# A change to a kernel

A Trainium2 kernel in raw Bass. Each change is traced through the code before it is run; then its result is given, and at the end why.

## The inputs

From the reference program:

~~~python
kernel_name = 'mk_gnn_resnorm_d2_gnn_r8_e627a1'
~~~

The reference program's inputs, by name, type and shape:

~~~text
x: float32 [6250, 64]
src: int32 [206250]
dst: int32 [206250]
edge_attr_64: float32 [206250, 64]
edge_type_4: int32 [206250]
L0_gnn_W1_w: float32 [64, 64]
L0_gnn_W1_b: float32 [64]
L0_gnn_W2_w: float32 [64, 64]
L0_gnn_W2_b: float32 [64]
L0_gnn_W_att_w: float32 [64, 64]
L0_gnn_W_att_b: float32 [64]
L0_gnn_a: float32 [128, 1]
L1_gnn_W_fc: float32 [64, 64]
L1_gnn_W_fcr: float32 [64, 64]
L1_gnn_loop_W: float32 [64, 64]
~~~

## The kernel

This version passes the check below. Parts that the changes do not touch are left out, as marked.

~~~python
import concourse.bass as bass
from concourse import mybir
from contextlib import ExitStack
P = 128
D = 64
N = 6250
E = 206250
TPC = 4
CH = TPC * P
NCH = -(-E // (2 * CH))
HT = NCH * TPC
HALF = HT * P
T = 2 * HT
SPC = 2 * TPC
NT = -(-N // P)
# ... lines 16 to 21 stand in the diff
BIG = float(2.0 ** 100)
NW = 32
META = 12
UNROLL = 8
# ... lines 26 to 28 left out
AIDED = [k for k in range(2 * NZ - 1, NCH - 2, NZ)]
# ... lines 30 to 67 left out
def gnn_kernel(nc, x, src, dst, edge_attr, edge_type, W1, b1, W2, b2, Watt, batt, a, Wfc, Wfcr, loopW, out):
    f32, i32, u32, bf16 = mybir.dt.float32, mybir.dt.int32, mybir.dt.uint32, mybir.dt.bfloat16
    ALU, ACT, AX = mybir.AluOpType, mybir.ActivationFunctionType, mybir.AxisListType
    ds = bass.ds
# ... lines 72 to 74 left out
    sdd = nc.dram_tensor("sdd", (NPAD,), f32).ap()
    ctx = ExitStack()
    with ctx:
        def sb(name, shape, dt=f32):
            return ctx.enter_context(nc.sbuf_tensor(name, shape, dt))
        def sem(name):
            return ctx.enter_context(nc.semaphore(name))
        srcT = sb("srcT", [P, T], u32)
        relT = sb("relT", [P, T])
        biasT = sb("biasT", [P, T], bf16)
# ... lines 85 to 91 stand in the diff
        hl = hh[:, 1, :].rearrange("p (t c) -> p t c", c=D)
        xtb = hh[:, :, :].rearrange("p a b -> p (a b)")[:, 0:NT * XW].rearrange("p (t c) -> p t c", c=XW)
        ident = sb("ident", [P, P])
        pick = sb("pick", [P, 2, P])
        iota = sb("iota", [P, P])
        iota_i = sb("iota_i", [P, P], i32)
        ones = sb("ones", [1, P])
        tiny = sb("tiny", [P, 1])
        zero = sb("zero", [P, 1])
        W1b = sb("W1b", [D + 1, D + 1])
        b2b = sb("b2b", [P, D])
# ... lines 103 to 112 left out
        bndM = sb("bndM", [P, 2])
        cont = sb("cont", [P, 1], bf16)
        join = sb("join", [P, 8])
# ... lines 116 to 132 left out
        M = [carve(CH) for _ in range(2)]
# ... lines 134 to 150 left out
        merged = [carve(GT * P) for _ in range(2)]
# ... lines 152 to 167 left out
        Y = carve1(CH)
        V = [carve1(SPC * P).rearrange("p (s c) -> p s c", c=P) for _ in range(2)]
        assert at1[0] <= ACCW
        x1T = big[:, 2 * CH:2 * CH + NG * PAIRS * P]
        at[0] = 0
        reach2 = carve(2 * NCH)[0:1, :].rearrange("p (h k) -> p h k", h=2)
        drow = carve(HT * 2 + 1, i32)
        negs = carve(HT * 2, bf16)
        rows_dst = carve(BLK * P, i32).rearrange("p (b j) -> p b j", j=P)
        rowf = carve(BLK * P).rearrange("p (b j) -> p b j", j=P)
        dT = carve(T)
# ... lines 179 to 185 stand in the diff
        node_sum = sb("node_sum", [P, 2, NT])
        sd_nodes = sb("sd_nodes", [P, NT])
        ps = ctx.enter_context(nc.psum_tensor("ps", [P, 8 * 512], f32))
        def bank(i, a=0, b=512):
            return ps[:, i * 512 + a:i * 512 + b]
        ohn = [bank(3, i * SPC * NW, (i + 1) * SPC * NW).rearrange("p (s w) -> p s w", w=NW) for i in range(4)]
        s_const = sem("const_ready")
        s_clear = sem("totals_cleared")
        s_w = sem("weights_loaded")
# ... lines 195 to 197 left out
        s_x = sem("x_loaded")
# ... lines 199 to 221 left out
        s_xtd = sem("xtab_stored")
        s_dve = sem("dve_chain")
        layers = []
# ... lines 225 to 232 stand in the diff
        for L in range(2):
            layers.append({n: sem(f"{n}{L}") for n in both_layers + own[L]})
        s_sdst_edge = sem("sdst_of_edges")
        s_score = sem("scores_ready")
        s_score_spread = sem("scores_spread")
        s_score_turned = sem("scores_turned")
# ... lines 239 to 254 left out
        s_root = sem("root_plus_bias")
        NCONST = 22
        s_apart = sem("apart")
        def apart(eng):
            eng.sem_inc(s_apart, 1)
# ... lines 260 to 264 left out
        def chunk_meta(eng, k, count):
            _, got = nc.values_load_multi_w_load_instructions(
                meta[0:1, ds(k * META, count)], engines=[eng.engine], min_val=0, max_val=N,
                skip_runtime_bounds_check_because="dst values, N for padding, or a difference of two")
# ... lines 269 to 272 left out
        def _(sp):
            def tiles_of(rows_, arr, done):
                whole = E // P // P * P
                nb, rest = whole // P, E // P - whole
                sp.dma_start(rows_[:, 0:nb, :], arr[0:whole * P].rearrange("(b q j) -> q b j", q=P, j=P)).then_inc(done, 16)
                sp.dma_start(rows_[0:rest, nb, :],
                             arr[whole * P:(whole + rest) * P].rearrange("(q j) -> q j", j=P)).then_inc(done, 16)
                sp.dma_start(rows_[rest:rest + 1, nb, 0:E % P],
                             arr[(whole + rest) * P:E].rearrange("(q j) -> q j", q=1)).then_inc(done, 16)
# ... lines 282 to 285 left out
            for lo, hi in ((0, full // 16 * 16), (full // 16 * 16, full)):
                sp.dma_start(xp[lo:hi, :, :], x[lo * NT:hi * NT, :].rearrange("(p t) c -> p t c", t=NT)).then_inc(s_xp, 16)
            sp.dma_start(xp[full:full + 1, 0:N - full * NT, :],
                         x[full * NT:N, :].rearrange("(p t) c -> p t c", p=1)).then_inc(s_xp, 16)
# ... lines 290 to 292 left out
            for i, lo in enumerate(range(0, NT, XG)):
# ... lines 294 to 296 left out
                sp.dma_start(xtab.rearrange("(p t) c -> p t c", p=P)[:, lo:hi, :], xtb[:, lo:hi, :]).then_inc(s_xtd, 16)
# ... lines 298 to 315 left out
            sp.dma_start(sdst[:, 0:NPAD], sdd.rearrange("(o n) -> o n", o=1).to_broadcast([P, NPAD])).then_inc(s_sdl, 16)
# ... lines 317 to 319 left out
            sp.dma_start(cont[:, :], negd[HALF:HALF + 1].rearrange("(a b) -> a b", b=1).to_broadcast([P, 1])).then_inc(s_cont, 16)
            def list_rows(L, i):
                first = HALF + AIDED[0] * CH + 3 * P
                sp.dma_start(src_row[:, :],
                             src[ds(i * (NZ * CH) + first, P)].rearrange("(a e) -> a e", a=1)).then_inc(L["row_list"], 16)
            def fetch_rows(L, tab, w, i):
                sp.wait_ge(L["row_list"], i * 16 + 16)
                for half, done in enumerate(("rows_low", "rows_high")):
                    if not isinstance(i, int):
                        sp.wait_ge(L["rows_kept"], 2 * i + half - 1)
                    apart(sp)
                    for lo in range(half * HW, (half + 1) * HW, 8):
                        _, at_ = nc.values_load_multi_w_load_instructions(
                            src_row[0:1, lo:lo + 8], engines=[sp.engine], min_val=0, max_val=N - 1,
                            skip_runtime_bounds_check_because="src holds node numbers")
                        for p in range(8):
                            sp.dma_start(landed[lo + p:lo + p + 1, 0:w], tab[ds(at_[p], 1), :]).then_inc(L[done], 16)
# ... lines 337 to 342 left out
            sp.wait_ge(s_xtd, 32)
            help_gather(layers[0], xtab, XW)
            with sp.Fori(0, NG) as g:
                sp.wait_ge(layers[0]["h_ready"], g + 1)
                sp.dma_start(htab[ds(g * (GT * P), GT * P), :].rearrange("(t p) c -> p t c", p=P),
                             hs[:, ds(g * GT, GT), :]).then_inc(layers[0]["h_stored"], 16)
            sp.wait_ge(layers[0]["h_stored"], 16 * NG)
            help_gather(layers[1], htab, D)
            for g in range(NG):
                sp.wait_ge(layers[1]["rows_done"], g + 1)
                full = min(GT, (N - g * GT * P) // P)
                sp.dma_start(out[g * GT * P:(g * GT + full) * P, :].rearrange("(t p) c -> p t c", p=P),
                             hs[:, g * GT:g * GT + full, :]).then_inc(s_out, 16)
            rest = N % P
            sp.dma_start(out[N - rest:N, :], hs[0:rest, NT - 1, :]).then_inc(s_out, 16)
            sp.wait_ge(s_out, 16 * (NG + 1))
        @block.gpsimd
        def _(g):
# ... lines 361 to 365 left out
            g.memset(ident[:, :], 0.0).then_inc(s_const, 1)
# ... lines 367 to 369 left out
            g.iota(iota_i[:, :], pattern=[[1, P]], base=0, channel_multiplier=0).then_inc(s_const, 1)
# ... lines 371 to 375 left out
            def gather(L, first, last, tab, zz, w, freed):
                for k in range(first, last):
                    if k >= NZ:
                        g.wait_ge(freed, k - NZ + 1)
                    for s in whole_slots(k // UNROLL, k)[:SPC - aided(k)]:
                        rows_ = min(E - (HALF + k * CH + s // 2 * P), P) if s % 2 else P
                        g.indirect_dma_start(zz[k % NZ][0:rows_, s, 0:w], None, tab[:, :],
                                             bass.IndirectOffsetOnAxis(ap=srcT[0:rows_, k * SPC + s:k * SPC + s + 1], axis=0)
                                             ).then_inc(L[f"z_loaded_{k % NZ}"], 16)
            g.wait_ge(s_srcT, 1)
# ... lines 386 to 412 stand in the diff
            for t in range(NG + 2):
                q, f = t - 1, t - 2
                if t < NG:
# ... lines 416 to 426 stand in the diff
        @block.scalar
        def _(act):
            for view, w in ((wAtt[:, 0:D], Watt), (wa[:, 0:1], a[0:D, :]), (wa[:, 1:2], a[D:2 * D, :]),
                            (wAtt[:, D:D + 1], batt.rearrange("(o i) -> o i", i=1))):
                act.dma_start(view, w).then_inc(s_watt, 16)
            for view, w in ((wW1, W1), (wW2[:, 0:D], W2), (wW2[:, D:P], W2), (wWfc[:, 0:D], Wfc), (wWfc[:, D:P], Wfc),
                            (wWfcr[:, 0:D], Wfcr), (wWfcr[:, D:P], Wfcr), (loopS[:, :], loopW),
                            (b2b[:, :], b2.rearrange("(i o) -> i o", i=1).to_broadcast([P, D]))):
                act.dma_start(view, w).then_inc(s_w, 16)
            act.wait_ge(s_const, NCONST)
            act.dma_start(W1b[D:D + 1, 0:D], b1.rearrange("(i o) -> i o", i=1)).then_inc(s_w, 16)
            act.wait_ge(s_xp, 48)
            for lo in range(0, NT, XG):
                hi = min(lo + XG, NT)
                act.activation(xtb[:, lo:hi, 0:D], xp[:, lo:hi, :], ACT.Copy).then_inc(s_xpart, 1)
# ... lines 442 to 450 stand in the diff
                    act.wait_ge(L["fac_product"], k + 1)
                    if late(m, n4):
                        act.wait_ge(L["acc_done"], (k - 3) * SPC)
                    act.activation(fac[:, 2 * s4:2 * s4 + 2], bank(7, 0, 2), ACT.Exp,
                                   scale=-1.0).then_inc(L["fac_ready"], 1)
            def load_flags(L, m, u, lag):
                k, s4, n4, _, _ = lagged(m, u, lag)
                if live(m, k):
                    if late(m, n4):
                        act.wait_ge(L["max_done"], k - 3)
                    for h in range(2):
                        part = negd[ds(h * HALF + k * CH, CH)].rearrange("(a e) -> a e", a=1)
                        act.dma_start(neg[s4][h * D:(h + 1) * D, 0:CH], part.to_broadcast([D, CH])).then_inc(L[f"neg_loaded_{s4}"], 16)
# ... lines 464 to 478 left out
            def keep_rows(L, m, u, zz, w, freed):
                for lag, half, done in ((-2, 0, "rows_low"), (1, 1, "rows_high")):
                    k, _, _, _, _ = lagged(m, u, lag)
                    if (u - lag) % NZ == NZ - 1 and (not isinstance(m, int) or aided(k)):
                        i = m - 1 if half == 0 else m - 2
                        act.wait_ge(L[done], (i + 1) * (16 * HW))
                        act.wait_ge(freed, k - NZ + 1)
                        act.activation(zz[NZ - 1][half * HW:(half + 1) * HW, SPC - 1, 0:w], landed[half * HW:(half + 1) * HW, 0:w],
                                       ACT.Copy).then_inc(L["rows_kept"], 1)
            def step0(m, u):
# ... lines 489 to 491 left out
                if live(m, k):
                    act.wait_ge(s_exponent, k + 1)
                    if late(m, n2):
                        act.wait_ge(L["onehot_ready"], (k - 1) * SPC)
                    act.activation(pe_[:, s2 * SPC:(s2 + 1) * SPC], pd[:, s2 * SPC:(s2 + 1) * SPC], ACT.Exp).then_inc(s_exp, 1)
                k, s4, _, _, _ = lagged(m, u, 2)
                if live(m, k):
# ... lines 499 to 501 left out
                    act.activation(eb.rearrange("p (s c) -> p s c", c=D),
                                   es[:, s4 * SPC:(s4 + 1) * SPC].unsqueeze(2).to_broadcast([P, SPC, D]),
                                   ACT.Copy).then_inc(s_score_spread, 1)
                exp_fac(L, m, u, 3)
                load_flags(L, m, u, 0)
            act.wait_ge(s_tab, 1)
            run_steps(act, 6, step0)
# ... lines 509 to 514 stand in the diff
                    act.wait_ge(L["var_ready"], t - 1)
                act.activation(square[t % 2], ybuf[t % 2], ACT.Square).then_inc(L["squared"], 1)
                act.wait_ge(L["var_ready"], t + 1)
# ... lines 518 to 523 stand in the diff
                    act.wait_ge(L["prodT"], t + 1)
# ... lines 525 to 530 stand in the diff
                    act.wait_ge(L["h_product"], r + 1)
                    act.activation(hs[:, r * GT:(r + 1) * GT, :], v3(bank(6 + r % 2, 0, GT * D)), ACT.Copy).then_inc(L["h_ready"], 1)
                if 0 <= q < NG:
                    act.wait_ge(L["x1T"], q + 1)
                    act.activation(x1T[:, q * PAIRS * P:(q + 1) * PAIRS * P], bank(3, 0, PAIRS * P), ACT.Copy).then_inc(L["x1Ts"], 1)
                    act.activation(xs[:, q * GT:(q + 1) * GT, :], v3(x1b[q % 2])[:, 0:GT, :], ACT.Copy).then_inc(L["x1_kept"], 1)
# ... lines 537 to 546 stand in the diff
                k, _, _, s2, n2 = lagged(m, u, 3)
                if live(m, k):
                    act.wait_ge(s_exp_by_edge, k + 1)
                    if late(m, n2):
                        act.wait_ge(L["sum_done"], k - 1)
                    act.activation(V[s2][:, :, D:P], bank(4).rearrange("p (s c) -> p s c", c=D), ACT.Copy).then_inc(s_exp_out, 1)
                k, _, _, s2, n2 = lagged(m, u, 0)
                if live(m, k):
# ... lines 555 to 557 left out
                    act.activation(edT[s2], bank(0), ACT.Copy).then_inc(s_edge_out, 1)
# ... lines 559 to 566 left out
            act.wait_ge(s_sdst_edge, NCH * SPC)
            load_edges(0, 0, 0)
            load_edges(0, 1, 0)
# ... lines 570 to 575 stand in the diff
                    if t >= 2:
# ... lines 577 to 582 stand in the diff
        def _(pe):
            pe.wait_ge(s_const, NCONST)
            def rows_transposed(n):
                pe.wait_ge(s_rowf, n)
                for b in range(BLK):
                    q = min(P, T - b * P)
                    last = pe.transpose(ps[:, b * P:b * P + q], rowf[0:q, b, :], ident[0:q, 0:q])
                last.then_inc(s_rowT, 1)
            pe.wait_ge(s_watt, 16 * 4)
            pe.matmul(bank(7, 0, D + 1), wa[:, 0:1].to_broadcast([D, P]), wAtt, start=True, stop=True)
            pe.matmul(bank(7, D + 1, 2 * D + 2), wa[:, 1:2].to_broadcast([D, P]), wAtt, start=True, stop=True).then_inc(s_vsp, 1)
            rows_transposed(1)
            pe.wait_ge(s_w, 16 * 10)
# ... lines 596 to 601 stand in the diff
            pe.wait_ge(s_wS, 1)
            pe.wait_ge(s_dT, 1)
            for b in range(-(-T // 512)):
                w = min(512, T - b * 512)
                last = pe.matmul(bank(4 + b, 0, w), ones[0:1, :], dT[0:1, b * 512:b * 512 + w], start=True, stop=True)
            last.then_inc(s_bc, 1)
            rows_transposed(3)
            def fac_products(L, m, u, lag):
                k, _, _, s2, n2 = lagged(m, u, lag)
                if live(m, k):
                    pe.wait_ge(L["drop_ready"], k + 1)
                    if late(m, k):
                        pe.wait_ge(L["fac_ready"], k)
# ... lines 615 to 622 stand in the diff
                        pe.wait_ge(L["acc_done"], k * SPC)
                    b = ring(m, u, lag)[0] if slots == NZ else s2
                    apart(pe)
                    reach, = chunk_meta(pe, k, 1)
                    with pe.If(reach < NW):
                        for s in range(SPC):
                            last = pe.matmul(bank(5 + s % 2, 0, NW)[0:rows_, :], lhs[b][:, s, 0:rows_],
                                             oh[s2][:, s, 0:NW], start=s < 2, stop=s >= SPC - 2)
                        last.then_inc(L["sum_done"], 1)
                    with pe.Else():
# ... lines 633 to 635 left out
                        last.then_inc(L["sum_done"], 1)
            def step0(m, u):
# ... lines 638 to 640 left out
                if live(m, k):
# ... lines 642 to 644 left out
                    for i in range(TPC):
                        last = pe.matmul(bank(s2, i * P, (i + 1) * P), eb[:, i * P:(i + 1) * P], ident[:, :], start=True, stop=True)
                    last.then_inc(s_score_turned, 1)
                k, _, _, s2, _ = lagged(m, u, 3)
                if live(m, k):
# ... lines 650 to 652 left out
                    for i in range(TPC):
                        last = pe.matmul(bank(2, 2 * i, 2 * i + 2), M[s2][:, i * P:(i + 1) * P],
                                         ident[:, 0:P:D], start=True, stop=True)
                    last.then_inc(s_max_turned, 1)
# ... lines 657 to 676 stand in the diff
                    last = pe.matmul(bank(t % 2, i * (D + 1), (i + 1) * (D + 1)), merged[t % 2][0:D + 1, i * P:(i + 1) * P], W1b[:, :],
                                     start=True, stop=True)
                last.then_inc(L["n_product"], 1)
            def x1_products(q, use, weights, done):
# ... lines 681 to 683 left out
                last.then_inc(L[done], 1)
            n_products(0)
            n_products(1)
            for t in range(NG + 2):
# ... lines 688 to 700 left out
                if t < NG:
                    pe.wait_ge(L["prodTs"], t + 1)
                    if t >= 2:
                        pe.wait_ge(L["centred"], t - 1)
# ... lines 705 to 716 left out
            for q in range(NG):
                if q < 2:
                    pe.wait_ge(L["h_ready"], NG + q - 1)
# ... lines 720 to 757 left out
                    for i in range(TPC):
                        last = pe.matmul(bank(2, i * P, (i + 1) * P), edT[s2][:, i * P:(i + 1) * P], WRd[:, :], start=True, stop=True)
                    last.then_inc(s_eh_by_edge, 1)
# ... lines 761 to 775 stand in the diff
            chain = Chain(dve, s_dve)
            dve.memset(xp[96:P, N % NT:NT, :], 0.0).then_inc(s_xpad, 1)
            dve.memset(sdst[:, NPAD:ACCW], 0.0)
            dve.wait_ge(s_rsrc, 48)
            chain(dve.tensor_copy(rowf, rows_src))
            dve.sem_inc(s_rowf, 1)
# ... lines 782 to 784 left out
            chain(dve.tensor_scalar(v_const[:, :], vsd[:, :, D], 0.125, None, ALU.mult))
# ... lines 786 to 797 left out
            dve.sem_inc(s_srcT, 1)
# ... lines 799 to 802 left out
            for t in range(0, NT, XG):
# ... lines 804 to 806 left out
                dve.tensor_scalar(xtb[:, t:t + n, D + 1], node_sum[:, 0, t:t + n], 0.125, v_const[:, 0:1],
                                  ALU.mult, ALU.add).then_inc(s_xtb, 1)
            dve.sem_inc(s_sdn, 1)
# ... lines 810 to 817 left out
            dve.sem_inc(s_wS, 1)
            dve.wait_ge(s_rdst, 48)
            chain(dve.tensor_copy(rowf, rows_dst))
            dve.sem_inc(s_rowf, 1)
            dve.wait_ge(s_rowT, 2)
            chain(dve.tensor_copy(dT, ps[:, 0:T]))
            dve.sem_inc(s_dT, 1)
            dve.wait_ge(s_rtype, 48)
            chain(dve.tensor_copy(rowf, rows_src))
            dve.sem_inc(s_rowf, 1)
# ... lines 828 to 830 left out
            dve.sem_inc(s_negs, 1)
            dve.wait_ge(s_bc, 1)
            for h in range(2):
                base = ps[:, 4 * 512 + h * HT:4 * 512 + (h + 1) * HT]
                dve.tensor_tensor(halves(relT)[h], dT[:, h * HT:(h + 1) * HT], base, ALU.subtract)
                chain(dve.tensor_tensor(halves(relC)[h].rearrange("p (k i) -> p k i", i=TPC),
                                        dT[:, h * HT:(h + 1) * HT].rearrange("p (k i) -> p k i", i=TPC),
                                        base[:, ::TPC].unsqueeze(2).to_broadcast([P, NCH, TPC]), ALU.subtract))
                if h == 1:
                    chain(dve.tensor_copy(join[:, 0:1], base[:, 0:1]))
                    chain(dve.tensor_scalar(bnd[:, :], base[:, ::TPC], join[:, 0:1], -BIG, ALU.not_equal, ALU.mult))
                row = dT[0:1, h * HT:(h + 1) * HT].rearrange("p (k i) -> p k i", i=TPC)
                dve.tensor_copy(metas[:, :, 1:1 + SPC].rearrange("p k (i h) -> p h k i", h=2)[:, h, :, :], row)
                nxt = dT[0:1, (h + 1) * HT - (NCH - 1) * TPC:(h + 1) * HT:TPC] if h else dT[0:1, TPC:HT + 1:TPC]
                n_next = NCH - h
# ... lines 846 to 860 stand in the diff
                else:
                    dve.wait_ge(L[f"z_loaded_{z8}"], n8 * (16 * (SPC - 1)) + 16 * SPC)
                    if late(m, n8):
                        dve.wait_ge(L["rows_kept"], 2 * n8)
            def scans(L, m, u, lag, scores, forward):
                k, s4, n4, s2, n2 = lagged(m, u, lag)
                dve.wait_ge(L[f"neg_loaded_{s4}"], (n4 + 1) * 32)
                prev = -BIG if isinstance(k, int) and k == 0 else M[1 - s2][:, CH - 1:CH]
                if late(m, k - 1):
                    dve.wait_ge(L["bnd_done"], k)
                dve.tensor_tensor_scan(forward, neg[s4][:, 0:CH], scores, prev, ALU.add, ALU.max).then_inc(L["fwd_done"], 1)
                dve.wait_ge(L["fwd_done"], k + 1)
                dve.tensor_tensor_scan(M[s2][:, ::-1], neg[s4][:, CH:0:-1], forward[:, ::-1], -BIG,
                                       ALU.add, ALU.max).then_inc(L["max_done"], 1)
# ... lines 875 to 877 left out
                if isinstance(k, int) and k == 0:
                    dve.memset(drop[:, 0:1], 0.0).then_inc(L["drop_ready"], 1)
                else:
# ... lines 881 to 908 stand in the diff
                        if s < 2:
                            dve.scalar_tensor_tensor(win, win, fac[0:rows_, 2 * s4 + h:2 * s4 + h + 1], new,
                                                     ALU.mult, ALU.add).then_inc(L["acc_done"], 1)
                        else:
                            dve.tensor_tensor(win, win, new, ALU.add).then_inc(L["acc_done"], 1)
            def step0(m, u):
                L = layers[0]
                add_windows(L, m, u, 6, D + 1)
                k, s4, _, s2, _ = lagged(m, u, 1)
                if live(m, k):
                    if late(m, k - 3):
                        dve.wait_ge(layers[0]["onehot_ready"], (k - 3) * SPC)
# ... lines 921 to 923 left out
                    with dve.If(reach < NW):
                        dve.tensor_tensor(ohn[s4], iota[:, 0:NW].unsqueeze(1).to_broadcast([P, SPC, NW]),
                                          table(relC, k).unsqueeze(2).to_broadcast([P, SPC, NW]), ALU.is_equal).then_inc(s_sdst_edge, 1)
                        dve.wait_ge(s_sdst_edge, k * SPC + 1)
                        both = junk.rearrange("p (i h w) -> p h i w", h=2, w=NW)
                        for h in range(2):
                            dve.tensor_tensor(both[:, h, :, :], ohn[s4].rearrange("p (i h) w -> p h i w", h=2)[:, h, :, :],
                                              sdst[:, ds(first[h], NW)].unsqueeze(1).to_broadcast([P, TPC, NW]), ALU.mult).then_inc(s_sdst_edge, 1)
                        dve.wait_ge(s_sdst_edge, k * SPC + 3)
                        dve.tensor_reduce(mine, junk.rearrange("p (s w) -> p s w", w=NW), AX.X, ALU.add).then_inc(s_sdst_edge, SPC - 3)
                    with dve.Else():
                        at_ = chunk_meta(dve, k, 1 + SPC)[1:]
# ... lines 936 to 944 left out
                if live(m, k):
                    rows_landed(L, m, k, z8, n8)
                    dve.wait_ge(s_sdst_edge, (k + 1) * SPC)
                    if isinstance(k, int) and k < NZ:
# ... lines 949 to 951 left out
                        dve.tensor_tensor(ts[:, sl], us[:, sl], ss_row, ALU.add).then_inc(s_score_part, 1)
                    else:
                        dve.tensor_tensor(ts[:, sl], us[:, sl], z0[z8][:, :, D + 1], ALU.add).then_inc(s_score_part, 1)
                    dve.wait_ge(s_score_part, 2 * k + 1)
                    dve.tensor_tensor(ubb[:, sl], ts[:, sl], table(biasT, k), ALU.add).then_inc(s_score_part, 1)
# ... lines 957 to 959 left out
                    dve.scalar_tensor_tensor(es[:, s4 * SPC:(s4 + 1) * SPC], ubb[:, sl], 0.2, ubb[:, sl], ALU.mult, ALU.max).then_inc(s_score, 1)
                k, s4, _, s2, n2 = lagged(m, u, 4)
                if live(m, k):
# ... lines 963 to 965 left out
                    dve.tensor_tensor(pd[:, s2 * SPC:(s2 + 1) * SPC], es[:, s4 * SPC:(s4 + 1) * SPC], bank(2, 0, SPC),
                                      ALU.subtract).then_inc(s_exponent, 1)
# ... lines 968 to 974 left out
                if live(m, k):
                    dve.wait_ge(s_exp, k + 1)
                    if late(m, n2):
                        dve.wait_ge(L["sum_done"], k - 1)
                    apart(dve)
                    reach, = chunk_meta(dve, k, 1)
                    with dve.If(reach < NW):
                        dve.tensor_tensor(oh[s2][:, :, 0:NW], ohn[s4], pe_[:, s2 * SPC:(s2 + 1) * SPC].unsqueeze(2).to_broadcast([P, SPC, NW]),
                                          ALU.mult).then_inc(L["onehot_ready"], SPC)
                    with dve.Else():
                        for s in range(SPC):
                            dve.tensor_scalar(oh[s2][:, s, :], iota[:, :], relT[:, ds(k * SPC + s, 1)],
# ... lines 987 to 1011 stand in the diff
                return dve.tensor_scalar(sm, sm, 1.0 / D, None, ALU.mult)
# ... lines 1013 to 1018 stand in the diff
                dve.wait_ge(L["squared"], t + 1)
                chain(dve.tensor_reduce(sm[:, 2 * GT:3 * GT], v3(square[t % 2]), AX.X, ALU.add))
                dve.tensor_scalar(sm[:, 3 * GT:4 * GT], sm[:, 2 * GT:3 * GT], 1.0 / D, 1e-5, ALU.mult, ALU.add).then_inc(L["var_ready"], 1)
            def reciprocal_root(L, t):
                root = small[t % 2][:, 4 * GT:5 * GT]
                dve.wait_ge(L["std_ready"], t + 1)
                return dve.reciprocal(root, root)
# ... lines 1026 to 1032 stand in the diff
            for b in prod + x1b:
                last = dve.memset(b[:, GT * D:PAIRS * P], 0.0)
            chain(last)
            def neighbours(t):
                dve.wait_ge(L["n_product"], t + 1)
# ... lines 1038 to 1040 left out
                chain(dve.tensor_scalar(rden, nb[:, :, D], 1e-9, None, ALU.add))
                chain(dve.reciprocal(rden, rden))
                if t >= 2:
                    dve.wait_ge(L["sum_ready"], t - 1)
# ... lines 1045 to 1047 left out
                dve.tensor_tensor(v3(prod[t % 2])[:, 0:GT, :], v3(share[t % 2]), xs[:, t * GT:(t + 1) * GT, :],
                                  ALU.mult).then_inc(L["xn_ready"], 1)
            neighbours(0)
            neighbours(1)
            for q in range(NG):
                y = ybuf[q % 2]
                dve.wait_ge(L["w2_product"], q + 1)
                dve.wait_ge(L["sum_ready"], q + 1)
# ... lines 1056 to 1064 left out
                scale(L, chain, q, v3(x1b[q % 2])[:, 0:GT, :]).then_inc(L["x1_ready"], 1)
# ... lines 1066 to 1071 left out
            dve.sem_inc(L["layer_done"], 1)
            def step1(m, u):
# ... lines 1074 to 1076 left out
                if live(m, k):
# ... lines 1078 to 1081 left out
                    dve.tensor_tensor(Xs, bank(1), M[s2], ALU.subtract).then_inc(s_below_max, 1)
                k, _, _, s2, n2 = lagged(m, u, 3)
                z8, n8 = ring(m, u, 3)
                if live(m, k):
                    if late(m, n2):
                        dve.wait_ge(L["sum_done"], k - 1)
                    apart(dve)
                    reach, = chunk_meta(dve, k, 1)
                    with dve.If(reach < NW):
                        dve.tensor_tensor(oh[s2][:, :, 0:NW], iota[:, 0:NW].unsqueeze(1).to_broadcast([P, SPC, NW]),
                                          table(relC, k).unsqueeze(2).to_broadcast([P, SPC, NW]), ALU.is_equal
                                          ).then_inc(L["onehot_ready"], SPC)
                    with dve.Else():
                        for s in range(SPC):
                            dve.tensor_scalar(oh[s2][:, s, :], iota[:, :], relT[:, ds(k * SPC + s, 1)], None,
                                              ALU.is_equal).then_inc(L["onehot_ready"], 1)
# ... lines 1098 to 1101 left out
                    dve.tensor_tensor(Y, bank(2), z[z8][:, 0:SPC * D], ALU.add).then_inc(s_sum_h_eh, 1)
                    dve.wait_ge(s_exp_out, k + 1)
                    dve.wait_ge(s_sum_h_eh, k + 1)
                    dve.tensor_tensor(V[s2][:, :, 0:D], bank(4).rearrange("p (s c) -> p s c", c=D), Y.rearrange("p (s c) -> p s c", c=D),
                                      ALU.mult).then_inc(s_values, 1)
            run_steps(dve, 5, step1)
            L = layers[1]
            chain = Chain(dve, L["dve_epi"])
            join_halves(L, P, chain)
            for t in range(NG + 2):
                q, f = t - 1, t - 2
                if t < NG:
                    dve.wait_ge(L["den_out"], t + 1)
                    nb = ps[:, t % 2 * 1024:t % 2 * 1024 + GT * P].rearrange("p (t c) -> p t c", c=P)
                    cell = v3(share[t % 2])
                    chain(dve.reciprocal(cell, cell))
                if f >= 0:
# ... lines 1119 to 1133 stand in the diff
def kernel(**inputs):
    import numpy as _np
    import concourse.bacc as _bacc
# ... lines 1137 to 1151 left out
~~~

## The check

Each version is built for the chip and then run in the instruction-level simulator with its race detector on. The run must end, and the outputs must be finite and agree with the reference within bounds. A version can fail by a data race, a semaphore race, a deadlock, NaN or inf, wrong values, a read of memory that it has not written, or a refusal by the build. The simulator fills memory that was never written with NaN and refuses most reads of bytes that still belong to an earlier tile.

## Change 1, to the kernel above

~~~diff
--- before.py
+++ after.py
@@ -16,6 +16,7 @@
 NPAD = NT * P
 ACCW = NPAD + P
 GT = 7
+SHIFT = GT * P
 NG = NT // GT
 PAIRS = -(-GT // 2)
 XW = D + 2
@@ -85,7 +86,8 @@
         relC = sb("relC", [P, T], bf16)
         meta = sb("meta", [1, NCH * META], i32)
         bnd = sb("bnd", [P, NCH])
-        acc = [sb("accA", [P, ACCW]), sb("accB", [P, ACCW])]
+        acc = sb("acc", [P, ACCW + 2 * SHIFT])
+        group_at = sb("group_at", [1, NG], i32)
         xs = sb("xs", [P, NT, D])
         hh = sb("hh", [P, 2, NT * D])
         hs = hh[:, 0, :].rearrange("p (t c) -> p t c", c=D)
@@ -179,7 +181,7 @@
         rows_src = hh[:, :, :].rearrange("p a b -> p (a b)")[:, NT * XW:NT * XW + BLK * P].bitcast(i32).rearrange(
             "p (b j) -> p b j", j=P)
         XG = 25
-        xv = acc[0][:, 0:XG * D].rearrange("p (t c) -> p t c", c=D)
+        xv = acc[:, 0:XG * D].rearrange("p (t c) -> p t c", c=D)
         xvd = big[:, NT * D:2 * NT * D].rearrange("p (t c) -> p t c", c=D)
         vsd = sb("vsd", [P, 2, D + 1])
         v_const = sb("v_const", [P, 2])
@@ -225,8 +227,8 @@
         both_layers = (
             *(f"neg_loaded_{i}" for i in range(4)), *(f"z_loaded_{i}" for i in range(NZ)),
             "fwd_done", "max_done", "drop_ready", "bnd_done", "fac_product", "fac_ready",
-            "onehot_ready", "sum_done", "acc_done", "merged_0", "merged", "n_product", "sum_ready", "rows_done",
-            "dve_epi", "centred", "squared", "var_ready", "std_ready", "join_product", "join_done", "join_ready", "join_exp", "rows_low", "rows_high", "rows_kept", "row_list")
+            "onehot_ready", "sum_done", "acc_done", "aligned", "n_product", "sum_ready", "rows_done",
+            "dve_epi", "centred", "squared", "var_ready", "std_ready", "join_product", "join_part", "join_done", "join_ready", "join_exp", "rows_low", "rows_high", "rows_kept", "row_list")
         own = (("xn_ready", "prodT", "prodTs", "w2_product", "x1_ready", "x1_kept", "x1T", "x1Ts", "h_product", "hl_product",
                 "h_ready", "hl_ready", "h_stored", "layer_done"),
                ("den_out", "share_ready", "mean_ready", "root_ready"))
@@ -386,27 +388,13 @@
             gather(layers[0], 0, NZ, x, z0, D, layers[0]["sum_done"])
             g.wait_ge(s_xtd, 32)
             gather(layers[0], NZ, NCH, xtab, z0, XW, layers[0]["sum_done"])
-            def merge(L, t, rows_):
-                if t < NG:
-                    if t >= 2:
-                        g.wait_ge(L["n_product"], t - 1)
-                    cols = slice(t * GT * P, (t + 1) * GT * P)
-                    g.tensor_tensor(merged[t % 2][0:rows_, :], acc[0][0:rows_, cols], acc[1][0:rows_, cols], ALU.add).then_inc(L["merged"], 1)
             L = layers[0]
-            g.wait_ge(s_x, 32)
-            g.wait_ge(s_w, 160)
-            for t in range(NG):
-                g.tensor_tensor(hs[:, t * GT:(t + 1) * GT, :], xs[:, t * GT:(t + 1) * GT, :],
-                                b2b[:, :].unsqueeze(1).to_broadcast([P, GT, D]), ALU.add).then_inc(s_root, 1)
-            g.wait_ge(L["merged_0"], 1)
-            merge(L, 1, D + 1)
+            g.wait_ge(s_root, 1)
             for t in range(NG):
                 if t >= 2:
                     g.wait_ge(L["centred"], t - 1)
-                g.wait_ge(s_root, t + 1)
                 g.wait_ge(L["xn_ready"], t + 1)
                 g.tensor_tensor(v3(summed[t % 2]), hs[:, t * GT:(t + 1) * GT, :], v3(share[t % 2]), ALU.add).then_inc(L["sum_ready"], 1)
-                merge(L, t + 2, D + 1)
             g.wait_ge(L["h_stored"], 16 * NG)
             gather(layers[1], 0, NCH, htab, z1, D, s_sum_h_eh)
             L = layers[1]
@@ -416,11 +404,11 @@
                     g.wait_ge(L["share_ready"], t + 1)
                     cell = v3(prod[t % 2])[:, 0:GT, :]
                     g.tensor_tensor(cell, cell, hl[:, t * GT:(t + 1) * GT, :], ALU.add).then_inc(L["sum_ready"], 1)
-                if f >= 0:
+                if 0 <= f < NG - 1:
                     g.wait_ge(L["root_ready"], f + 1)
                     g.tensor_tensor(hs[:, f * GT:(f + 1) * GT, :], v3(ybuf[f % 2]), spread(small[f % 2][:, 4 * GT:5 * GT]),
                                     ALU.mult).then_inc(L["rows_done"], 1)
-                if 0 <= q < NG:
+                if 0 <= q < NG - 1:
                     g.wait_ge(L["mean_ready"], q + 1)
                     y = v3(ybuf[q % 2])
                     g.tensor_tensor(y, y, spread(small[q % 2][:, GT:2 * GT]), ALU.subtract).then_inc(L["centred"], 1)
@@ -442,9 +430,8 @@
             full = (NT - 1) * P
             act.dma_start(xs[:, 0:NT - 1, :], x[0:full, :].rearrange("(t p) c -> p t c", p=P)).then_inc(s_x, 16)
             act.dma_start(xs[0:N - full, NT - 1, :], x[full:N, :]).then_inc(s_x, 16)
-            act.activation(acc[1][:, :], zero[:, :].to_broadcast([P, ACCW]), ACT.Copy).then_inc(s_clear, 1)
             act.wait_ge(s_xtb, 2)
-            act.activation(acc[0][:, :], zero[:, :].to_broadcast([P, ACCW]), ACT.Copy).then_inc(s_clear, 1)
+            act.activation(acc[:, :], zero[:, :].to_broadcast([P, ACCW + 2 * SHIFT]), ACT.Copy).then_inc(s_clear, 1)
             def exp_fac(L, m, u, lag):
                 k, s4, n4, _, _ = lagged(m, u, lag)
                 if live(m, k):
@@ -509,6 +496,18 @@
             def join_exp(L):
                 act.wait_ge(L["join_ready"], 1)
                 act.activation(join[:, 6:8], join[:, 4:6], ACT.Exp).then_inc(L["join_exp"], 1)
+            def group_starts(L):
+                apart(act)
+                _, at_ = nc.values_load_multi_w_load_instructions(
+                    group_at[0:1, 0:NG], engines=[act.engine], min_val=0, max_val=NPAD,
+                    skip_runtime_bounds_check_because="first columns of node groups")
+                act.wait_ge(L["join_done"], 1)
+                return at_
+            def align(L, at_, t, rows_):
+                if t < NG:
+                    if t >= 2:
+                        act.wait_ge(L["n_product"], t - 1)
+                    act.activation(merged[t % 2][0:rows_, :], acc[0:rows_, ds(at_[t], SHIFT)], ACT.Copy).then_inc(L["aligned"], 1)
             def square_and_root(L, t):
                 act.wait_ge(L["centred"], t + 1)
                 if t >= 2:
@@ -518,6 +517,9 @@
                 act.activation(small[t % 2][:, 4 * GT:5 * GT], small[t % 2][:, 3 * GT:4 * GT], ACT.Sqrt).then_inc(L["std_ready"], 1)
             L = layers[0]
             join_exp(L)
+            at_ = group_starts(L)
+            align(L, at_, 0, D + 1)
+            align(L, at_, 1, D + 1)
             for t in range(NG + 2):
                 q, r = t - 1, t - 2
                 if t < NG:
@@ -525,6 +527,7 @@
                     if t:
                         act.wait_ge(L["w2_product"], t)
                     act.activation(prodT[:, :], bank(2, 0, PAIRS * P), ACT.Copy).then_inc(L["prodTs"], 1)
+                align(L, at_, t + 2, D + 1)
                 if 0 <= q < NG:
                     square_and_root(L, q)
                 if r >= 0:
@@ -537,10 +540,8 @@
             for q in range(NG):
                 act.wait_ge(L["hl_product"], q + 1)
                 act.activation(hl[:, q * GT:(q + 1) * GT, :], v3(bank(6 + (NG + q) % 2, 0, GT * D)), ACT.Copy).then_inc(L["hl_ready"], 1)
-            act.wait_ge(L["merged"], NG - 1)
-            act.wait_ge(L["merged_0"], 1)
-            for t in acc:
-                act.activation(t[:, :], zero[:, :].to_broadcast([P, ACCW]), ACT.Copy).then_inc(L["rows_done"], 1)
+            act.wait_ge(L["aligned"], NG)
+            act.activation(acc[:, :], zero[:, :].to_broadcast([P, ACCW + 2 * SHIFT]), ACT.Copy).then_inc(L["rows_done"], 1)
             def step1(m, u):
                 L = layers[1]
                 keep_rows(L, m, u, z1, D, s_sum_h_eh)
@@ -570,6 +571,9 @@
             run_steps(act, 5, step1, ahead=3)
             L = layers[1]
             join_exp(L)
+            at_ = group_starts(L)
+            align(L, at_, 0, P)
+            align(L, at_, 1, P)
             for t in range(NG + 2):
                 if t < NG:
                     act.wait_ge(L["n_product"], t + 1)
@@ -577,6 +581,7 @@
                         act.wait_ge(L["share_ready"], t - 1)
                     nb = ps[:, t % 2 * 1024:t % 2 * 1024 + GT * P].rearrange("p (t c) -> p t c", c=P)
                     act.activation(v3(share[t % 2]), nb[:, :, D:P], ACT.Identity, bias=tiny[:, :]).then_inc(L["den_out"], 1)
+                    align(L, at_, t + 2, P)
                 if t >= 2:
                     square_and_root(L, t - 2)
         @block.tensor
@@ -596,6 +601,7 @@
             pe.transpose(bank(6, 0, D)[0:D, :], wW1, ident[0:D, 0:D])
             for i, w in enumerate((wW2, wWfc, wWfcr)):
                 pe.transpose(bank(6, (i + 1) * D, (i + 2) * D), w, ident[0:D, 0:D])
+            pe.matmul(bank(6, 5 * D, 6 * D), ones[0:1, :], b2b[0:1, :], start=True, stop=True)
             pe.matmul(bank(6, 4 * D, 5 * D), wWfc, loopS[:, :], start=True, stop=True).then_inc(s_wT, 1)
             pe.wait_ge(s_srcT, 1)
             rows_transposed(2)
@@ -615,8 +621,15 @@
                     for h in range(2):
                         last = pe.matmul(bank(7, h, h + 1), pick[:, h, :], drop[:, s2:s2 + 1], start=True, stop=True)
                     last.then_inc(L["fac_product"], 1)
+            def join_products(L):
+                pe.wait_ge(L["bnd_done"], NCH)
+                pe.wait_ge(L["fac_ready"], NCH)
+                pe.matmul(bank(7, 100, 101), pick[:, 0, :], M[(NCH - 1) % 2][:, CH - 1:CH], start=True, stop=True)
+                pe.matmul(bank(7, 101, 102), pick[:, 1, :], bndM[:, (NCH - 1) % 2:(NCH - 1) % 2 + 1], start=True, stop=True).then_inc(L["join_product"], 1)
             def sums(L, m, u, lag, lhs, slots, rows_):
                 k, _, _, s2, _ = lagged(m, u, lag)
+                if isinstance(k, int) and k == NCH - 1:
+                    join_products(L)
                 if live(m, k):
                     pe.wait_ge(L["onehot_ready"], (k + 1) * SPC)
                     if late(m, k):
@@ -657,20 +670,9 @@
                 fac_products(L, m, u, 3)
             pe.wait_ge(s_tab, 1)
             run_steps(pe, 6, step0)
-            def join_products(L):
-                pe.wait_ge(L["bnd_done"], NCH)
-                pe.wait_ge(L["fac_ready"], NCH)
-                pe.matmul(bank(7, 100, 101), pick[:, 0, :], M[(NCH - 1) % 2][:, CH - 1:CH], start=True, stop=True)
-                pe.matmul(bank(7, 101, 102), pick[:, 1, :], bndM[:, (NCH - 1) % 2:(NCH - 1) % 2 + 1], start=True, stop=True).then_inc(L["join_product"], 1)
             L = layers[0]
-            join_products(L)
-            def wait_merged(L, t):
-                if t:
-                    pe.wait_ge(L["merged"], t)
-                else:
-                    pe.wait_ge(L["merged_0"], 1)
             def n_products(t):
-                wait_merged(L, t)
+                pe.wait_ge(L["aligned"], t + 1)
                 if t >= 2:
                     pe.wait_ge(L["xn_ready"], t - 1)
                 for i in range(GT):
@@ -761,15 +763,12 @@
             pe.wait_ge(layers[0]["layer_done"], 1)
             run_steps(pe, 5, step1)
             L = layers[1]
-            join_products(L)
-            pe.wait_ge(L["join_done"], 1)
             for t in range(NG):
+                pe.wait_ge(L["aligned"], t + 1)
                 if t >= 2:
                     pe.wait_ge(L["share_ready"], t - 1)
                 for i in range(GT):
-                    for h in range(2):
-                        last = pe.matmul(ps[:, t % 2 * 1024 + i * P:t % 2 * 1024 + (i + 1) * P],
-                                         acc[h][:, (t * GT + i) * P:(t * GT + i + 1) * P], ident[:, :], start=h == 0, stop=h == 1)
+                    last = pe.transpose(ps[:, t % 2 * 1024 + i * P:t % 2 * 1024 + (i + 1) * P], merged[t % 2][:, i * P:(i + 1) * P], ident[:, :])
                 last.then_inc(L["n_product"], 1)
         @block.vector
         def _(dve):
@@ -846,15 +845,22 @@
                 dve.tensor_tensor(reach2[:, h, 0:n_next], nxt, dT[0:1, h * HT:h * HT + (n_next - 1) * TPC + 1:TPC], ALU.subtract)
             chain(dve.tensor_scalar(reach2[:, 1, NCH - 1:NCH], dT[0:1, T - TPC:T - TPC + 1], -1.0, float(N), ALU.mult, ALU.add))
             chain(dve.tensor_tensor(metas[:, :, 0], reach2[:, 0, :], reach2[:, 1, :], ALU.max))
+            plain, moved = (reach2[:, h, 0:NG] for h in range(2))
+            chain(dve.tensor_scalar(plain, iota[0:1, 0:NG], float(SHIFT), None, ALU.mult))
+            chain(dve.tensor_scalar(moved, plain, dT[0:1, HT:HT + 1], float(SHIFT), ALU.is_gt, ALU.mult))
+            chain(dve.tensor_tensor(group_at[:, :], plain, moved, ALU.add))
             dve.wait_ge(s_rowT, 3)
             for h in range(2):
                 last = dve.tensor_scalar(halves(biasT)[h], ps[:, h * HT:(h + 1) * HT], 0.0, 0.625, ALU.is_equal, ALU.mult)
             chain(last)
             dve.wait_ge(s_sdl, 16)
-            dve.wait_ge(s_clear, 2)
+            dve.wait_ge(s_clear, 1)
             dve.wait_ge(s_negd, 16)
             dve.sem_inc(s_tab, 1)
             dve.wait_ge(s_cont, 16)
+            dve.wait_ge(s_x, 32)
+            dve.wait_ge(s_xtd, 32)
+            dve.tensor_tensor(hs, xs[:, :, :], bank(6, 5 * D, 6 * D).unsqueeze(1).to_broadcast([P, NT, D]), ALU.add).then_inc(s_root, 1)
             def rows_landed(L, m, k, z8, n8):
                 if z8 < NZ - 1:
                     dve.wait_ge(L[f"z_loaded_{z8}"], n8 * (16 * SPC) + 16 * len(whole_slots(m, k)))
@@ -881,28 +887,43 @@
                     dve.tensor_scalar(drop[:, s2:s2 + 1], M[s2][:, 0:1], prev, 0.0, ALU.subtract, ALU.max).then_inc(L["drop_ready"], 1)
                 dve.scalar_tensor_tensor(bndM[:, s2:s2 + 1], M[s2][:, 0:1], bnd[:, ds(k, 1)], bndM[:, 1 - s2:2 - s2],
                                          ALU.add, ALU.max).then_inc(L["bnd_done"], 1)
+            def join_factors(L):
+                dve.wait_ge(L["join_product"], 1)
+                done = L["join_part"]
+                dve.tensor_copy(join[:, 0:2], bank(7, 100, 102)).then_inc(done, 1)
+                dve.wait_ge(done, 1)
+                dve.tensor_tensor(join[:, 2:3], join[:, 0:1], cont[:, 0:1], ALU.add).then_inc(done, 1)
+                dve.wait_ge(done, 2)
+                dve.tensor_tensor(join[:, 3:4], join[:, 2:3], join[:, 1:2], ALU.max).then_inc(done, 1)
+                dve.wait_ge(done, 3)
+                dve.tensor_tensor(join[:, 4:5], join[:, 2:3], join[:, 3:4], ALU.subtract).then_inc(done, 1)
+                dve.tensor_tensor(join[:, 5:6], join[:, 1:2], join[:, 3:4], ALU.subtract).then_inc(done, 1)
+                dve.wait_ge(done, 5)
+                dve.sem_inc(L["join_ready"], 1)
             def add_windows(L, m, u, lag, rows_):
                 k, s4, _, _, _ = lagged(m, u, lag)
                 if not live(m, k):
                     return
+                if isinstance(k, int) and k == NCH - 1:
+                    join_factors(L)
                 dve.wait_ge(L["sum_done"], k + 1)
                 dve.wait_ge(L["fac_ready"], k + 1)
                 apart(dve)
                 reach, *first = chunk_meta(dve, k, 3)
                 if L is layers[1] and isinstance(k, int) and k == 0:
-                    dve.wait_ge(layers[0]["rows_done"], 2)
+                    dve.wait_ge(layers[0]["rows_done"], 1)
                 with dve.If(reach < NW):
                     if late(m, k):
                         dve.wait_ge(L["acc_done"], k * SPC)
                     for h in range(2):
-                        win = acc[h][0:rows_, ds(first[h], NW)]
+                        win = acc[0:rows_, ds(first[h] + h * SHIFT, NW)]
                         dve.scalar_tensor_tensor(win, win, fac[0:rows_, 2 * s4 + h:2 * s4 + h + 1], bank(5 + h, 0, NW)[0:rows_, :],
                                                  ALU.mult, ALU.add).then_inc(L["acc_done"], TPC)
                 with dve.Else():
                     at_ = chunk_meta(dve, k, 1 + SPC)[1:]
                     for s in range(SPC):
                         h = s % 2
-                        win = acc[h][0:rows_, ds(at_[s], P)]
+                        win = acc[0:rows_, ds(at_[s] + h * SHIFT, P)]
                         new = bank(5 + h, s // 2 * P, (s // 2 + 1) * P)[0:rows_, :]
                         if not (isinstance(k, int) and k == 0 and s < 2):
                             dve.wait_ge(L["acc_done"], k * SPC + s - 1)
@@ -987,25 +1008,15 @@
                                               pe_[:, s2 * SPC + s:s2 * SPC + s + 1], ALU.is_equal, ALU.mult).then_inc(L["onehot_ready"], 1)
             run_steps(dve, 6, step0)
             def join_halves(L, rows_, chain):
-                dve.wait_ge(L["join_product"], 1)
-                dve.wait_ge(L["acc_done"], NCH * SPC)
-                chain(dve.tensor_copy(join[:, 0:2], bank(7, 100, 102)))
-                chain(dve.tensor_tensor(join[:, 2:3], join[:, 0:1], cont[:, 0:1], ALU.add))
-                chain(dve.tensor_tensor(join[:, 3:4], join[:, 2:3], join[:, 1:2], ALU.max))
-                chain(dve.tensor_tensor(join[:, 4:5], join[:, 2:3], join[:, 3:4], ALU.subtract))
-                chain(dve.tensor_tensor(join[:, 5:6], join[:, 1:2], join[:, 3:4], ALU.subtract))
-                dve.sem_inc(L["join_ready"], 1)
                 dve.wait_ge(L["join_exp"], 1)
                 apart(dve)
                 at_ = chunk_meta(dve, 0, 3)[2:]
+                dve.wait_ge(L["acc_done"], NCH * SPC)
                 for h in range(2):
-                    one = acc[h][0:rows_, ds(at_[0], 1)]
+                    one = acc[0:rows_, ds(at_[0] + h * SHIFT, 1)]
                     chain(dve.tensor_scalar(one, one, join[0:rows_, 6 + h:7 + h], None, ALU.mult))
-                dve.sem_inc(L["join_done"], 1)
-                if L is layers[1]:
-                    return
-                dve.tensor_tensor(merged[0][0:rows_, :], acc[0][0:rows_, 0:GT * P], acc[1][0:rows_, 0:GT * P],
-                                  ALU.add).then_inc(L["merged_0"], 1)
+                seam = acc[0:rows_, ds(at_[0], SHIFT)]
+                dve.tensor_tensor(seam, seam, acc[0:rows_, ds(at_[0] + SHIFT, SHIFT)], ALU.add).then_inc(L["join_done"], 1)
             def mean(L, chain, t):
                 sm = small[t % 2][:, GT:2 * GT]
                 chain(dve.tensor_reduce(sm, v3(ybuf[t % 2]), AX.X, ALU.add))
@@ -1013,6 +1024,8 @@
             def centre(L, chain, t):
                 chain(mean(L, chain, t))
                 y = v3(ybuf[t % 2])
+                if L is layers[1]:
+                    dve.wait_ge(L["centred"], t)
                 dve.tensor_tensor(y, y, spread(small[t % 2][:, GT:2 * GT]), ALU.subtract).then_inc(L["centred"], 1)
             def variance(L, chain, t):
                 sm = small[t % 2]
@@ -1026,7 +1039,6 @@
             def scale(L, chain, t, dest):
                 chain(reciprocal_root(L, t))
                 return dve.tensor_tensor(dest, v3(ybuf[t % 2]), spread(small[t % 2][:, 4 * GT:5 * GT]), ALU.mult)
-            dve.wait_ge(s_x, 32)
             L = layers[0]
             chain = Chain(dve, L["dve_epi"])
             join_halves(L, D + 1, chain)
@@ -1119,15 +1131,20 @@
                     variance(L, chain, f)
                 if t < NG:
                     dve.tensor_tensor(v3(prod[t % 2])[:, 0:GT, :], nb[:, :, 0:D], cell, ALU.mult).then_inc(L["share_ready"], 1)
-                if f >= 0:
+                if 0 <= f < NG - 1:
                     reciprocal_root(L, f).then_inc(L["root_ready"], 1)
+                elif f == NG - 1:
+                    scale(L, chain, f, hs[:, f * GT:(f + 1) * GT, :]).then_inc(L["rows_done"], 1)
                 if 0 <= q < NG:
                     dve.wait_ge(L["sum_ready"], q + 1)
                     if q >= 2:
                         dve.wait_ge(L["rows_done"], q - 1)
                     y = v3(ybuf[q % 2])
                     chain(dve.scalar_tensor_tensor(y, v3(prod[q % 2])[:, 0:GT, :], 0.0, xs[:, q * GT:(q + 1) * GT, :], ALU.max, ALU.add))
-                    mean(L, chain, q).then_inc(L["mean_ready"], 1)
+                    if q < NG - 1:
+                        mean(L, chain, q).then_inc(L["mean_ready"], 1)
+                    else:
+                        centre(L, chain, q)
 _INS = ['x', 'src', 'dst', 'edge_attr_64', 'edge_type_4', 'L0_gnn_W1_w', 'L0_gnn_W1_b', 'L0_gnn_W2_w', 'L0_gnn_W2_b',
         'L0_gnn_W_att_w', 'L0_gnn_W_att_b', 'L0_gnn_a', 'L1_gnn_W_fc', 'L1_gnn_W_fcr', 'L1_gnn_loop_W']
 _OUTS = [((N, D), 'float32')]
~~~

### Trace

1. The hunks, in order.
- Constants: `SHIFT = GT * P` = 896. With N = 6250: NT = 49, NPAD = 6272, ACCW = 6400, NG = 7, NCH = 202, HT = 808, T = 1616.
- SBUF: one `acc` of 8192 columns replaces two of 6400; `group_at` is new; `xv` is re-pointed.
- Semaphores: `aligned` and `join_part` come in; `merged` and `merged_0` go.
- GpSimd: merges and `s_root` additions go; layer 1's last group moves to VectorE.
- ScalarE: one clear, `group_starts`, `align` into `merged`.
- TensorE: a b2 product into `bank(6, 5 * D, 6 * D)`, `join_products` inside `sums`, transposes of `merged` in layer 1.
- VectorE: `group_at`, `hs` from bank 6, `join_factors`, shifted windows, seam addition, last-group `scale`.

2. Space. The accumulators shrink from 51200 to 32768 bytes per partition; `group_at` adds 28. No space question arises.

3. Do the halves collide in one `acc`? Let b be the destination starting half 1. Half 0 windows start at most at b and end by b+127; half 1 starts at b+896. The largest start is 6250 + 896 and a 128-wide window ends at 7274, within 8192. The seam reads at most through 6249 + 1792 = 8041. Its output [b, b+896) and second input [b+896, b+1792) are disjoint.

4. Does `group_at` choose correctly? `plain` is 896t; `moved` is 896 where 896t > `dT[0:1, HT:HT+1]`, which is b. A group starting at or below b ends by b+895, inside the seam. A later group reads n+896, untouched half 1 sums. The largest start is 5376 + 896 = 6272, the declared bound. The `reach2` rows are reused after a chained `metas` operation. ScalarE waits `s_tab`, incremented after the `group_at` chain, before loading registers.

5. `align` slots. Align(0) and align(1) follow `join_done`; align(2) waits `n_product` ≥ 1, align(6) waits 5. Each wait retires the previous reader of `merged[t % 2]`. In layer 1, TensorE at t=2 waits aligned 3, produced in ScalarE's t=0 trip after n_product 1, so that loop advances. In layer 0, the position of `n_products(t + 2)` against `prodT` is in left-out lines.

6. `join_products` before the last sums. It waits `bnd_done` and `fac_ready` at 202, so ScalarE's bank 7 reads are over. `join_factors` waits `join_product` before waiting the last `sum_done`, and TensorE issues in that order. `join_part` values 1, 2, 3, 5 match the five increments.

7. Layer 1 transposes. `merged` blocks are 128×128 fp32, outputs stay within banks 0–1 or 2–3, and `share_ready` t-1 guards reuse. The old `join_done` wait survives through `aligned`. This equals the old identity product.

8. The b2 row. TensorE issues `pe.matmul(bank(6, 5 * D, 6 * D), ones[0:1, :], b2b[0:1, :], start=True, stop=True)` after `pe.wait_ge(s_w, 16 * 10)`: operands loaded, output columns 320–383 of bank 6, beside the other weight products. Legal and correct at that moment. VectorE reads it much later: `dve.tensor_tensor(hs, xs[:, :, :], bank(6, 5 * D, 6 * D)...` sits after `s_cont`, `s_x` and `s_xtd`. Does anything write bank 6 between?

9. TensorE continues in printed order: `rows_transposed(2)` fills ps columns 0–1615, banks 0–3. Then `for b in range(-(-T // 512))` with T = 1616 runs b = 0, 1, 2, 3, writing `bank(4 + b, 0, w)`: bank 4 and 5 full, bank 6 full at b=2, bank 7 with 80 columns. The b=2 product puts `dT[0:1, 1024:1536]` on all partitions, over columns 320–383 too. It uses `start=True`; under the Trainium skill's PSUM page, such a matmul overwrites its output. The b2 values are gone.

10. Can the VectorE read precede that? No: `dve.wait_ge(s_bc, 1)` comes earlier in its stream, and `s_bc` is incremented by the last of these products. `rows_transposed(3)` returns to banks 0–3 and does not restore bank 6. TensorE's later writes to bank 6 in `sums` need `onehot_ready`, from VectorE instructions after the `hs` one. So the read is ordered and deterministic, and sees destination numbers `dT[0, 1344:1408]`.

11. Effect. `hs = xs + dst numbers` instead of `xs + b2`. GpSimd adds `hs` to the share in layer 0, and the sum goes through centring over the 64 features. The 64 values are destinations at successive 128-edge blocks of the sorted list that the windows rely on, so they grow across features; centring does not remove them. They are finite and swamp unit-scale inputs, so layer 0 output is wrong at every node.

12. The `hs` alias: `xtb` occupies the first 3234 floats of `hh`, `hs` the first 3136. The added `s_xtd` ≥ 32 wait covers both stores of `xtb`. That part closes.

13. Layer 1 `rows_done`: GpSimd increments six times, VectorE once for f=6. `centre` waits `centred` ≥ 6, ordering that semaphore. Is the seventh `rows_done` ordered behind the sixth? VectorE at q=6 waits only 5; GpSimd's f=5 multiply follows `root_ready` 6, and `scale` for f=6 waits `std_ready` 7, which depends on `centred` 7 and VectorE, not on that multiply. SP's wait for 6 could in principle be met by VectorE's increment. In ordinary timing several VectorE and ScalarE operations separate them, but no wait closes it: a second fault, a possible semaphore race late in the run.

14. Ranking. The bank 6 overwrite occurs early and on every schedule, with no unordered access, and gives finite wrong numbers. The `rows_done` ordering is only possible by timing, though a strict detector could report it. The forecast is wrong values, with the semaphore race as the main alternative.

Verdict before the run: it gives wrong values (chance of passing: 3 in 100).

### Result

The version failed with a semaphore race.

~~~text
SemaphoreRace: DVE (I-30762) increments semaphore 209:rows_done1 from 6 to 7 and is not ordered after SP (I-3838)'s wait for it >= 6, which can be met by Pool (I-13848) (incremented it to 6) and also by this update: on hardware the wait may pass after either.
~~~

## Trying a fix

Step 13 found it: the message's `rows_done1` rise 6 to 7 is VectorE's last-group `scale`, unordered behind Pool's sixth, which SP's wait counts. VectorE must wait for 6. Steps 8 to 11's bank 6 overwrite remains; reading `b2b` directly also mends that.

~~~diff
--- before.py
+++ after.py
@@ -602,5 +602,4 @@
             for i, w in enumerate((wW2, wWfc, wWfcr)):
                 pe.transpose(bank(6, (i + 1) * D, (i + 2) * D), w, ident[0:D, 0:D])
-            pe.matmul(bank(6, 5 * D, 6 * D), ones[0:1, :], b2b[0:1, :], start=True, stop=True)
             pe.matmul(bank(6, 4 * D, 5 * D), wWfc, loopS[:, :], start=True, stop=True).then_inc(s_wT, 1)
             pe.wait_ge(s_srcT, 1)
@@ -861,5 +860,6 @@
             dve.wait_ge(s_x, 32)
             dve.wait_ge(s_xtd, 32)
-            dve.tensor_tensor(hs, xs[:, :, :], bank(6, 5 * D, 6 * D).unsqueeze(1).to_broadcast([P, NT, D]), ALU.add).then_inc(s_root, 1)
+            dve.wait_ge(s_w, 160)
+            dve.tensor_tensor(hs, xs[:, :, :], b2b[:, :].unsqueeze(1).to_broadcast([P, NT, D]), ALU.add).then_inc(s_root, 1)
             def rows_landed(L, m, k, z8, n8):
                 if z8 < NZ - 1:
@@ -1135,4 +1135,5 @@
                     reciprocal_root(L, f).then_inc(L["root_ready"], 1)
                 elif f == NG - 1:
+                    dve.wait_ge(L["rows_done"], NG - 1)
                     scale(L, chain, f, hs[:, f * GT:(f + 1) * GT, :]).then_inc(L["rows_done"], 1)
                 if 0 <= q < NG:
~~~

VectorE's seventh increment now follows all six Pool increments that SP's wait counts. Pool's sixth needs only `root_ready` 6, which VectorE gives one trip earlier, so no cycle forms. `b2b` holds b2 on every partition, and ten transfers give `s_w` its 160. The remaining risk is a numerical fault in the seam or in left-out lines that the race had hidden; the printed arithmetic shows none, so a pass is likely. Chance of passing: 87 in 100.

The patched version passed the check.

The run confirms that the race is gone and the outputs agree; the patched version was not run on a chip. The patch cures the race, giving up overlap of VectorE's last `scale` with GpSimd's sixth multiply, and drops the b2 product on TensorE. `dve.wait_ge(s_w, 160)` repeats order that `s_bc` already carries. GpSimd could instead keep the last multiply. No run tested that, or the `b2b` hunk alone.

## Why change 1 failed

An increment that a wait does not count, and that could stand in for one that it counts, must be ordered after that wait, or after the increments that it counts. This follows from counting: a wait for at least a number cannot tell whose increments made it. Before the change GpSimd made all seven in its own order, so none could stand in for another.

The second fault has its own rule: a PSUM product lasts only until the next write to its columns, here a later matmul with `start=True`. Before the change GpSimd read b2 from `b2b` in SBUF, which no product touches.

A chip could be harmed: SP could store group 5 of `hs` before GpSimd writes it. This needs the multiply to finish after VectorE's and ScalarE's remaining chain for group 6; no run shows whether it can.

The trace in hindsight. Step 13 found the right pair and wait. Step 14 went wrong by ranking that gap as "only possible by timing". It granted that "a strict detector could report it", yet weighed it as if the report depended on an unlucky schedule. The check runs "with its race detector on", which judges order by waits, while wrong values show only when finished outputs are compared. The printed wait of `q - 1` = 5 and the absence of any wait on GpSimd's f = 5 multiply already made the report expected.

The bank 6 finding of steps 8 to 11 holds by the code: `bank(4 + b, 0, w)` at b = 2 overwrites columns 320 to 383 before VectorE reads them. No printed run shows its effect, because the race stopped the failing version first. The patched version mends both, so its pass does not show what the overwrite alone would have done.

A small slip in step 3: 8041 is the exclusive end of the seam read; the last column is 8040. The conclusion stands.

To carry over. When one increment of a counted semaphore moves to another engine, check that the new increment is ordered after every wait for a lower count that it could meet, or after the increments which that wait counts. Under a race detector, rank such a gap ahead of wrong values that only the final comparison would show.
